# A change to a kernel

A Trainium2 kernel in Tile. Each change is traced through the code before it is run; then its result is given, and at the end why.

## The inputs

From the reference program:

~~~python
kernel_name = 'mk_adj_resnorm_d4_adj_256_2de995'
~~~

The reference program's inputs, by name, type and shape:

~~~text
x: float32 [3327, 256]
adj: int32 [3327, 3327]
L0_gnn_W_src_w: float32 [256, 256]
L0_gnn_W_src_b: float32 [256]
L0_gnn_W_tgt_w: float32 [256, 256]
L0_gnn_W_tgt_b: float32 [256]
L0_gnn_a_w: float32 [256]
L1_gnn_W: float32 [256, 256]
L1_gnn_a: float32 [512]
L2_gnn_W_fc: float32 [256, 256]
L2_gnn_b_fc: float32 [256]
L2_gnn_w_att: float32 [512]
L2_gnn_b_att: float32 []
L3_gnn_t: float32 []
L3_gnn_W1: float32 [4, 256, 64]
L3_gnn_a1: float32 [4, 128]
L3_gnn_W2: float32 [4, 256, 64]
L3_gnn_a2: float32 [4, 128]
~~~

## The kernel

This version passes the check below. Parts that the changes do not touch are left out, as marked.

~~~python
from contextlib import ExitStack
import concourse.bass as bass
import concourse.tile as tile
from concourse import mybir
from concourse.masks import make_identity
from concourse._compat import with_exitstack
F32 = mybir.dt.float32
BF16 = mybir.dt.bfloat16
I32 = mybir.dt.int32
U32 = mybir.dt.uint32
U16 = mybir.dt.uint16
AF = mybir.ActivationFunctionType
ALU = mybir.AluOpType
AX = mybir.AxisListType
PSUM = bass.MemoryType.PSUM
DRAM = bass.MemoryType.DRAM
P = 128
BANK = 512
SLOPE = 0.2
# ... lines 20 to 26 stand in the diff
LEVELS = {
    4: (56, 38, 34, 30),
    6: (56, 39, 36, 33, 31, 28),
    7: (56, 40, 37, 35, 32, 30, 28),
    9: (56, 40, 37, 35, 33, 32, 30, 29, 27),
# ... lines 32 to 38 stand in the diff
    tc: tile.TileContext,
    x: bass.AP,
    x_t: bass.AP,
    adj: bass.AP,
    adj_t: bass.AP,
    w_src_t: bass.AP,
    b_src: bass.AP,
    w_tgt_t: bass.AP,
    b_tgt: bass.AP,
# ... lines 48 to 59 left out
):
    nc = tc.nc
    n, dim = x.shape
    nt = -(-n // P)
    kc = dim // P
# ... lines 65 to 67 left out
    def rows_of(it):
        return min(P, n - it * P)
    ctx.enter_context(nc.allow_non_contiguous_dma(reason="biases as columns, weights by heads"))
    const = ctx.enter_context(tc.tile_pool(name="const", bufs=1))
    nodes = ctx.enter_context(tc.tile_pool(name="nodes", bufs=1))
    small = ctx.enter_context(tc.tile_pool(name="small", bufs=4))
    dram = ctx.enter_context(tc.tile_pool(name="dram", bufs=1, space=DRAM))
    ident = const.tile([P, P], F32, name="ident")
# ... lines 76 to 92 left out
    def copy_rows(engine, dst, src):
        rows = dst.shape[0]
        whole = rows // 16 * 16
        for lo, hi in ((0, whole), (whole, rows)):
            if lo < hi:
                engine.dma_start(dst[lo:hi], src[lo:hi])
# ... lines 99 to 102 left out
    def load_row(work, src, name, tag=None):
        size = src.shape[0]
# ... lines 105 to 118 left out
            t = work.tile([P, dim], F32, tag="spread", name="dots", bufs=4)
# ... lines 120 to 124 left out
        pn = rows_of(it)
# ... lines 126 to 165 left out
    def residual_norm(work, dst, acc, total, skip, pn):
        inv = small.tile([P, 1], F32, tag="inv", name="inv")
        nc.vector.reciprocal(inv[:pn], total[:pn])
        y = work.tile([P, dim], F32, tag="spread", name="y")
        nc.vector.scalar_tensor_tensor(
            y[:pn], acc, inv[:pn], skip, op0=ALU.mult, op1=ALU.add
        )
        norm(dst, y[:pn], pn)
    sizes = [nt // 4 + (b < nt % 4) for b in range(4)]
# ... lines 175 to 183 stand in the diff
        mv = small.tile([P, len(block), 2], F32, tag="mvs", name="mvs")
        if rows_of(block[-1]) < P:
            nc.vector.memset(mv, 1.0)
        for s, it in enumerate(block):
            pn = rows_of(it)
# ... lines 189 to 201 left out
        for s, it in enumerate(block):
# ... lines 203 to 210 left out
    def sparse0(lost):
        GROUP, TURNS, LEAD, SPREAD = 4, 22, 8, 8
        starts = [sum(SETS[:s]) for s in range(len(SETS))]
        with ExitStack() as s0:
            const0 = s0.enter_context(tc.tile_pool(name="s_const", bufs=1))
# ... lines 216 to 222 stand in the diff
                        mybir.EngineType.PE, mybir.EngineType.DVE, mybir.EngineType.Activation,
                        mybir.EngineType.Pool,
                    }
                )
            )
            w_tgt = const0.tile([P, kc, ROW], F32, name="w_tgt0")
            nc.sync.dma_start(w_tgt[:, :, :dim], w_tgt_t.rearrange("(c p) f -> p c f", p=P))
            nc.vector.memset(w_tgt[:, :, dim:], 0.0)
            a_row = load_row(const0, a_w, "a_row")
# ... lines 232 to 241 stand in the diff
                nc.vector.tensor_reduce(w_tgt[:, c, dim : dim + 1], t, axis=AX.X, op=ALU.add)
            nc.vector.tensor_scalar_mul(
                w_tgt[:, :, dim], w_tgt[:, :, dim], SLOPE
# ... lines 245 to 276 stand in the diff
                return own_d[s][at0 : at0 + P, :]
            def columns_of(it):
                pn = rows_of(it)
# ... lines 280 to 282 left out
            def project(p, xt, pn, weight, bias=None):
# ... lines 284 to 288 left out
                if bias is not None:
                    nc.tensor.matmul(
                        p[:pn, : weight.shape[2]], ones[:1, :pn], bias, start=False, stop=True
                    )
            def targets(it):
                xt, pn = columns_of(it)
                row = io0.tile([P, ROW], F32, tag="row", name="row", bufs=3)
                if pn < P:
                    nc.vector.memset(row, 0.0)
                pt = ps0.tile([P, BANK], F32, tag="acc", name="pt")
                project(pt, xt, pn, w_tgt, bt_row)
# ... lines 300 to 318 stand in the diff
                for s, size in enumerate(SETS)
            ]
# ... lines 321 to 393 stand in the diff
                            nc.vector.match_replace(
# ... lines 395 to 437 stand in the diff
                    )
                nc.vector.tensor_copy(ranks_i[:, :size], ranks[:, :size])
                placed[s] = ranks_i, payloads
                if s == 0:
                    permute(size, ranks, ranks_i, payloads)
                yield
            def permute(size, ranks, ranks_i, payloads):
                at = io0.tile([P, 2, max(SETS)], F32, tag="places", name="places", bufs=1)
                tile_i, tile_f, row_f = ranks_i[:, :size], at[:, 0, :size], at[:, 1, :size]
                nc.vector.tensor_scalar(
                    tile_i, tile_i, 7, None, op0=ALU.logical_shift_right
                )
                nc.vector.tensor_copy(tile_f, tile_i)
# ... lines 451 to 473 stand in the diff
                        pick[:, :size, None].to_broadcast([P, size, KMAX + 2]), op=ALU.mult,
                    )
                    nc.tensor.matmul(
                        sorted_ps[:, :cols], unit, moving.rearrange("p t k -> p (t k)"),
                        start=(t == 0), stop=(t == size - 1),
                    )
                lst = io0.tile([P, max(SETS), KMAX + 2], U32, tag="lst", name="lst")
# ... lines 481 to 484 left out
            def write_list(s, t):
                ranks_i, payloads = placed[s]
# ... lines 487 to 497 left out
            pens = {}
# ... lines 499 to 506 left out
            def cuts_of(kt):
                ends = list(range(0, kt, GROUP)) + [kt]
# ... lines 509 to 515 left out
            def gather_own(s, t):
                entry = held[s, t] = {"g": {}}
                lst = entry["lst"] = listed[s][:, t, :]
                own = entry["own"] = io0.tile([P, OWN], F32, tag="own", name="own_of", bufs=4)
# ... lines 520 to 523 left out
            def gather(q):
# ... lines 525 to 527 left out
                entry = held[s, t]
                g = gath.tile([P, GROUP, ROW], F32, tag=f"g{(q + SHIFT) % TURNS}", name="g")
                for k in range(k0, k1):
                    nc.gpsimd.indirect_dma_start(
                        out=g[:, k - k0, :], out_offset=None, in_=table_d[:, :],
                        in_offset=bass.IndirectOffsetOnAxis(
                            ap=entry["lst"][:, k : k + 1], axis=0
                        ),
                    )
                    if k % 2 and between:
                        between.pop(0)()
# ... lines 539 to 590 stand in the diff
                nc.vector.tensor_reduce(
                    top, sc[:, : kt + 1], axis=AX.X, op=ALU.max, negate=True
                )
                total = entry["total"] = io0.tile([P, 1], F32, tag="total", name="total", bufs=3)
                w = entry["w"] = io0.tile([P, KMAX + 1], F32, tag="w0", name="w0", bufs=3)
                nc.scalar.activation(
                    w[:, : kt + 1], sc[:, : kt + 1], AF.Exp, bias=top, accum_out=total
                )
            def combine(s, t, i):
                entry = held[s, t]
                kt, w = places[s, t], entry["w"]
                k0, k1 = cuts_of(kt)[i]
                g = entry["g"][k0]
                def scale(rows, k):
                    nc.scalar.activation(rows, rows, AF.Copy, scale=w[:, k : k + 1])
                def add_up(dst, rows, start=False, stop=False):
# ... lines 607 to 613 stand in the diff
                acc, m = entry["acc"], k1 - k0
                pairs = [g[:, k : k + 2, :dim] for k in range(0, m - 1, 2)]
                if i == 0:
                    for x, rows in enumerate(pairs):
                        add_up(acc, rows, start=x == 0)
                    add_up(acc[:, 0, :], own_row)
                else:
                    if m % 2:
                        add_up(acc[:, 1, :], g[:, m - 1, :dim])
                    for x, rows in enumerate(pairs):
                        add_up(acc, rows, stop=k1 == kt and x == len(pairs) - 1)
            def add_input(s, t):
                entry = held[s, t]
                inv = io0.tile([P, 1], F32, tag="inv0", name="inv0")
# ... lines 628 to 634 stand in the diff
                    y, entry["acc"][:, 1, :], inv, y, op0=ALU.mult, op1=ALU.add
                )
            def put_back(s, t):
                entry = held.pop((s, t))
                nc.gpsimd.indirect_dma_start(
                    out=sums_d[s][:, :],
                    out_offset=bass.IndirectOffsetOnAxis(
                        ap=entry["lst"][:, KMAX : KMAX + 1], axis=0
# ... lines 643 to 654 left out
            def settle(s):
# ... lines 656 to 667 left out
                size = SETS[s]
# ... lines 669 to 684 left out
            columns1 = const0.tile([P, EARLY], F32, name="columns1")
            rows1 = []
            turned1 = {}
            def load_next():
                nc.sync.dma_start(w1[:, :, :dim], l1_w_t.rearrange("(c p) f -> p c f", p=P))
                for v in (l1_a[dim:], l1_a[:dim]):
                    t = io0.tile([P, dim], F32, tag="minus", name="row1")
                    nc.sync.dma_start(
# ... lines 693 to 701 stand in the diff
                    nc.vector.tensor_mul(t, w1[:, c, :dim], rows1[x])
                    nc.vector.tensor_reduce(
# ... lines 704 to 710 stand in the diff
                    )
# ... lines 712 to 718 stand in the diff
                nc.scalar.activation(f[:, dim : dim + 1], last, AF.Exp)
                nc.scalar.activation(f[:, dim + 1 : dim + 2], last, AF.Exp, scale=SLOPE - 1.0)
                nc.scalar.activation(
                    columns1[:, it : it + 1], p[:, dim + 1 :], AF.Exp, scale=1.0 - SLOPE
                )
                nc.scalar.activation(f[:, :dim], p[:, :dim], AF.Copy, scale=f[:, dim : dim + 1])
                at0 = it * P
# ... lines 726 to 737 stand in the diff
            nc.vector.memset(none, 0.0)
            nc.vector.memset(none[:, dim : dim + 1], -FAR)
            nc.scalar.dma_start(table_d[0:1, :], none)
            first = neighbours(0)
# ... lines 742 to 747 stand in the diff
            ends, begins = {}, {}
            for q, (key, k0, k1) in enumerate(parts):
                if k1 == places[key]:
                    ends[q] = key
                if k0 == 0 and key[1] == 0:
                    begins[key[0]] = q
# ... lines 754 to 767 left out
            for q, key in ends.items():
                count = len(cuts_of(places[key]))
# ... lines 770 to 778 left out
            at = begins[len(SETS) - 1]
            at_step(at - 12, load_next)
            at_step(at - 6, dots_next, 0)
            at_step(at - 4, dots_next, 1)
            for s in range(len(SETS) - 1):
                for it in range(starts[s], starts[s] + SETS[s]):
                    at_step(at, turn_next, it)
                    at_step(at + 2, project_next, it)
                    at += 2
                if s == len(SETS) - 3:
# ... lines 789 to 795 stand in the diff
                at_step(at, read_lists, s)
                at -= SETS[s] // 2 + 1
# ... lines 798 to 804 stand in the diff
            done = 0
            for q in range(len(parts)):
                left = [(d, c) for d, c in owed.items() if d >= q]
                goal = max((-(-(c - done) // (d - q + 1)) for d, c in left), default=0)
                for _ in range(goal):
                    while next(ahead[0], ahead) is ahead:
                        ahead.pop(0)
# ... lines 812 to 819 left out
                if q in ends:
                    weights(*ends[q])
            for q in sorted(due):
                for what in due[q]:
                    what()
# ... lines 825 to 830 stand in the diff
                for _ in range(4):
                    yield
# ... lines 833 to 839 left out
    def dense0():
        with ExitStack() as l0:
            work = l0.enter_context(tc.tile_pool(name="work0", bufs=2))
            proj0 = l0.enter_context(tc.tile_pool(name="proj0", bufs=1))
            proj = proj0.tile([P, nt, dim], F32, name="proj")
            const0 = l0.enter_context(tc.tile_pool(name="const0", bufs=1))
            big0 = l0.enter_context(tc.tile_pool(name="big0", bufs=1))
            io0 = l0.enter_context(tc.tile_pool(name="io0", bufs=2))
            relus = l0.enter_context(tc.tile_pool(name="relus", bufs=8))
            ps_sc = l0.enter_context(tc.tile_pool(name="ps_sc", bufs=2, space=PSUM))
            ps0 = l0.enter_context(tc.tile_pool(name="ps0", bufs=1, space=PSUM))
            w_src = load_weight(work, w_src_t, 0, "w_src")
# ... lines 852 to 871 left out
                    pg = ps_sc.tile([P, BANK], F32, tag="sc", name="pg")
# ... lines 873 to 885 left out
                    pg = ps_sc.tile([P, BANK], F32, tag="sc", name="pr")
# ... lines 887 to 902 left out
            def finish0(it, z):
# ... lines 904 to 911 left out
                acc = ps0.tile([P, dim], F32, tag="acc", name="acc0")
# ... lines 913 to 916 left out
            for it in range(nt):
# ... lines 918 to 937 left out
                for lo, hi in zip(cuts, cuts[1:]):
                    width = hi - lo
                    adj_i = io0.tile([P, widest], I32, tag="adj", name="adj_i")
# ... lines 941 to 946 left out
                    sc = ps_sc.tile([P, width_sc], F32, tag="sc", name="sc")
# ... lines 948 to 959 left out
                    for q in range(G):
                        groups = [g for g in range(P // G) if g * G + q < pn]
                        for c in range(kc):
                            rs = []
                            for g in groups:
                                i = g * G + q
                                r = relus.tile([P, widest], F32, tag="relu", name="relu")
                                if turn % 8 in (1, 4, 6):
                                    nc.scalar.activation(
                                        r[:, :width], tgt_t[:, c, lo:hi], AF.Relu,
                                        bias=src[:, c, i : i + 1],
# ... lines 971 to 998 left out
    def layers(rs, early=0, rest=None):
        work = rs.enter_context(tc.tile_pool(name="work", bufs=2))
        feats = rs.enter_context(tc.tile_pool(name="feats", bufs=1))
        rates = rs.enter_context(tc.tile_pool(name="rates", bufs=1))
        edges = rs.enter_context(tc.tile_pool(name="edges", bufs=3))
        turn_p = rs.enter_context(tc.tile_pool(name="turn_p", bufs=1))
        ps = rs.enter_context(tc.tile_pool(name="ps", bufs=1, space=PSUM))
        spare = [0]
        def bank(i):
            return ps.tile([P, BANK], F32, tag=f"b{i}", name=f"acc{i}")
# ... lines 1009 to 1078 left out
                row = work.tile([P, P], F32, tag="spread", name="rate_rows", bufs=4)
# ... lines 1080 to 1101 left out
        def adjacent(j, b, first=False):
# ... lines 1103 to 1105 left out
            at = edges.tile([P, wide], BF16, tag="at", name="at")
# ... lines 1107 to 1142 left out
        def work_off(steps=1):
# ... lines 1144 to 1185 left out
                    inv = small.tile([P, 1], F32, tag="inv", name="inv")
# ... lines 1187 to 1228 left out
                o = turn_p.tile([P, pairs, wide], F32, tag="ht", name="o")
# ... lines 1230 to 1326 left out
                both = work.tile([P, 2, 2 * P], F32, tag="spread", name="both", bufs=4)
# ... lines 1328 to 1364 left out
            def load(t):
                nc.sync.dma_start(t[:, :, :dim], w.rearrange("(c p) f -> p c f", p=P))
                return load_row(work, row_src, "src", "spread"), load_row(work, row_dst, "dst", "spread")
            return load
        def load_heads(w, a):
            def load(t):
                for k in range(kc):
                    nc.sync.dma_start(
                        t[:, k, :dim].rearrange("p (h d) -> p h d", h=heads),
                        w[:, k * P : (k + 1) * P, :].rearrange("h p d -> p h d"),
                    )
                rows = []
                for s, name in enumerate(("src", "dst")):
                    r = work.tile([P, dim], F32, tag="spread", name=name, bufs=4)
                    nc.sync.dma_start(
                        r.rearrange("p (h d) -> p h d", h=heads),
                        bass.AP(
                            tensor=a.tensor, offset=a.offset + s * hd,
                            ap=[[0, P], [2 * hd, heads], [1, hd]],
                        ),
                    )
                    rows.append(r)
                return rows
# ... lines 1388 to 1402 left out
        for b, block in enumerate(blocks):
# ... lines 1404 to 1443 left out
    lost = nodes.tile([P, 2 * nt], F32, name="lost")
# ... lines 1445 to 1448 left out
    with ExitStack() as fs:
        ps_f = fs.enter_context(tc.tile_pool(name="ps_f", bufs=1, space=PSUM))
# ... lines 1451 to 1454 left out
        marks = ps_f.tile([1, 1], F32, name="marks")
        nc.tensor.matmul(marks, most[:, 0:1], most[:, 1:2], start=True, stop=True)
        marks_i = small.tile([1, 1], I32, tag="marks", name="marks_i")
# ... lines 1458 to 1509 left out
~~~

## The check

Each version is built for the chip and then run in the instruction-level simulator with its race detector on. The run must end, and the outputs must be finite and agree with the reference within bounds. A version can fail by a data race, a semaphore race, a deadlock, NaN or inf, wrong values, a read of memory that it has not written, or a refusal by the build. The simulator fills memory that was never written with NaN and refuses most reads of bytes that still belong to an earlier tile. Tile gives a tile its slot at its first write; tiles of one tag take their slots in the order in which the code first writes them, while other ready work may be reordered; a deadlock over slots is found when the kernel is built. The race detector takes semaphore waits and drains, with what follows from them, as order. Queue order serves between TensorE's matmuls and transposes, except in the row-tile case below; on another engine it does not order a compute instruction's write after an earlier compute instruction's read, whatever the distance. It also counts as data races, when nothing orders them, two engines on one PSUM bank and 32-partition quadrant, reads included; two matmuls from different row tiles of one tiling mode into one bank and quadrant; and two Pool instructions in which different Q7 cores both read or both write the same 16 partitions, the cores being counted from each operand's start partition. A wait on an engine's compute instruction covers its earlier compute instructions. Most reads of SBUF or PSUM bytes last written under another tensor's name are refused, padding included.

## Change 1, to the kernel above

~~~diff
--- before.py
+++ after.py
@@ -20,7 +20,6 @@
 EPS = 1e-5
 BIG = 1e30
 KMAX = 56
-CHUNK = 104
 FIRST = 3
 BASE = 4096
 SETS = (4, 7, 9, 6)
@@ -32,7 +31,9 @@
 }
 FAR = 1e6
 ROW = 260
-OWN = 772
+AT_X = 257
+AT_TGT = 513
+OWN = 773
 @with_exitstack
 def gat_stack(
     ctx: ExitStack,
@@ -175,9 +176,7 @@
     firsts = [sum(sizes[:b]) for b in range(4)]
     blocks = [list(range(f, f + s)) for f, s in zip(firsts, sizes)]
     wide = max(sizes) * P
-    assert nt % 2 == 0
-    halves = [(0, nt // 2 * P), (nt // 2 * P, n)]
-    wider = max(max(SETS), nt // 2) * P
+    banks_n = [(lo, min(n, lo + BANK)) for lo in range(0, n, BANK)]
     def cols_of(block):
         return block[0] * P, min(n, (block[-1] + 1) * P)
     def norms(block, ys):
@@ -216,7 +215,6 @@
             io0 = s0.enter_context(tc.tile_pool(name="s_io", bufs=2))
             gath = s0.enter_context(tc.tile_pool(name="gath", bufs=1))
             ps0 = s0.enter_context(tc.tile_pool(name="s_ps", bufs=2, space=PSUM))
-            assert max(SETS) * P <= 3 * BANK
             s0.enter_context(
                 tc.manual_schedule(
                     engines={
@@ -232,10 +230,12 @@
             bt_row = const0.tile([1, ROW], F32, name="bt_row")
             nc.vector.memset(bt_row, 0.0)
             nc.sync.dma_start(bt_row[:, :dim], b_tgt[None])
-            w_src = const0.tile([P, kc, dim], F32, name="w_src0")
-            nc.scalar.dma_start(w_src, w_src_t.rearrange("(c p) f -> p c f", p=P))
-            bs_row = const0.tile([1, dim], F32, name="bs_row")
-            nc.sync.dma_start(bs_row, b_src[None])
+            w_src = const0.tile([P, kc, dim + 1], F32, name="w_src0")
+            nc.scalar.dma_start(w_src[:, :, :dim], w_src_t.rearrange("(c p) f -> p c f", p=P))
+            nc.vector.memset(w_src[:, :, dim:], 0.0)
+            bs_row = const0.tile([1, dim + 1], F32, name="bs_row")
+            nc.vector.memset(bs_row[:, dim:], BIG)
+            nc.sync.dma_start(bs_row[:, :dim], b_src[None])
             for c in range(kc):
                 t = io0.tile([P, dim], F32, tag="minus", name="dots0")
                 nc.vector.tensor_mul(t, w_tgt[:, c, :dim], a_row)
@@ -245,32 +245,65 @@
             )
             ones = const0.tile([P, P], F32, name="ones")
             nc.vector.memset(ones, 1.0)
-            off_diag = const0.tile([P, P], F32, name="off_diag")
-            nc.vector.tensor_scalar(off_diag, ident, -1.0, 1.0, op0=ALU.mult, op1=ALU.add)
-            rev = const0.tile([P, nt * P], U16, name="rev")
-            for lo, hi in halves:
-                hi = -(-hi // P) * P
-                rev_i = io0.tile([P, nt * P // 2], I32, tag="adj_i", name="rev_i")
-                nc.gpsimd.iota(
-                    rev_i[:, : hi - lo], pattern=[[1, hi - lo]], base=BASE + lo,
-                    channel_multiplier=0,
-                )
-                nc.vector.tensor_copy(rev[:, lo:hi], rev_i[:, : hi - lo])
+            a_ps = ps0.tile([P, BANK], F32, tag="a", name="a_ps", bufs=1)
+            nc.scalar.mul(a_ps[:, :dim], a_row, 1.0 - SLOPE)
+            nc.scalar.copy(a_ps[:, dim : dim + 1], ones[:, :1])
+            raised = const0.tile([P, P], BF16, name="raised")
+            nc.vector.tensor_scalar_mul(raised, ident, float(BASE))
+            minus_one = const0.tile([P, P], BF16, name="minus_one")
+            nc.vector.tensor_scalar_mul(minus_one, ident, -1.0)
+            PIECE = 2 * BANK
+            pieces = [(lo, min(n, lo + PIECE)) for lo in range(0, n, PIECE)]
+            code = const0.tile([65, BANK], BF16, name="code")
+            nc.vector.memset(code, 0.0)
+            nc.vector.memset(code[64:65, :], 1.0)
+            for row, pattern in ((0, [[16, BANK // 16], [0, 16]]), (32, [[0, BANK // 16], [1, 16]])):
+                digit = io0.tile([P, PIECE], I32, tag="adj_i", name="digit", bufs=3)
+                nc.gpsimd.iota(digit[:33, :BANK], pattern=pattern, base=0, channel_multiplier=0)
+                nc.vector.tensor_copy(code[row : row + 1, :], digit[row : row + 1, :BANK])
+            leads = const0.tile([65, len(banks_n), P], BF16, name="leads")
+            nc.vector.memset(leads, 1.0)
+            for b, (lo, _) in enumerate(banks_n):
+                nc.vector.memset(leads[64:65, b, :], float(lo))
+            upto = const0.tile([P, P], F32, name="upto")
+            digit = io0.tile([P, PIECE], I32, tag="adj_i", name="digit", bufs=3)
+            nc.gpsimd.iota(digit[:, :P], pattern=[[1, P]], base=0, channel_multiplier=0)
+            nc.vector.tensor_copy(upto, digit[:, :P])
             own_i = const0.tile([P, nt], U32, name="own_i")
             for s, size in enumerate(SETS):
                 nc.gpsimd.iota(
                     own_i[:, starts[s] : starts[s] + size], pattern=[[P, size]], base=0,
                     channel_multiplier=1,
                 )
-            own_f = const0.tile([P, nt], F32, name="own_f")
-            nc.vector.tensor_copy(own_f, own_i)
+            marks = const0.tile([P, nt, 2], F32, name="own_marks")
+            nc.vector.tensor_copy(marks[:, :, 0], own_i)
+            minus_own = const0.tile([P, nt], F32, name="minus_own")
+            nc.vector.tensor_scalar_mul(minus_own, own_i, -1.0)
+            diag_i = const0.tile([P, nt], I32, name="diag_i")
+            nc.vector.memset(diag_i, 0)
+            for lo, hi in ((0, n // P), (n // P, nt)):
+                if lo < hi:
+                    nc.scalar.dma_start(
+                        diag_i[: min(P, n - lo * P), lo:hi],
+                        bass.AP(
+                            tensor=adj.tensor, offset=adj.offset + lo * P * (n + 1),
+                            ap=[[n + 1, min(P, n - lo * P)], [P * (n + 1), hi - lo]],
+                        ),
+                    )
+            nc.vector.tensor_copy(marks[:, :, 1], diag_i)
+            counts = const0.tile([P, nt, len(pieces) + 2], F32, name="counts")
+            nc.vector.memset(counts, 0.0)
+            nc.vector.tensor_scalar(
+                counts[:, :, len(pieces)], marks[:, :, 1], -1.0, -float(KMAX),
+                op0=ALU.mult, op1=ALU.add,
+            )
             x_t_p = x_t.rearrange("(c p) n -> p c n", p=P)
             own_d = []
             for s, size in enumerate(SETS):
                 lo, hi = starts[s] * P, min(n, (starts[s] + size) * P)
                 own_d.append(dram.tile([size * P, OWN], F32, name=f"own{s}_d"))
                 if s == 0:
-                    copy_rows(nc.gpsimd, own_d[s][: hi - lo, dim : 2 * dim], x[lo:hi, :])
+                    copy_rows(nc.gpsimd, own_d[s][: hi - lo, AT_X : AT_X + dim], x[lo:hi, :])
             def own_rows(it):
                 s = max(s for s in range(len(SETS)) if starts[s] <= it)
                 at0 = (it - starts[s]) * P
@@ -300,19 +333,20 @@
                 yield
                 nc.scalar.copy(row[:pn], pt[:pn, :ROW])
                 nc.scalar.dma_start(table_d[1 + it * P : 1 + it * P + pn, :], row[:pn])
-                nc.scalar.dma_start(own_rows(it)[:, 2 * dim :], row)
+                nc.scalar.dma_start(own_rows(it)[:, AT_TGT:], row)
                 yield
             def sources(it):
                 xt, pn = columns_of(it)
-                pss = ps0.tile([P, BANK], F32, tag="ps", name="pss", bufs=1)
+                yield
+                pss = ps0.tile([P, BANK], F32, tag="v", name="pss", bufs=3)
                 project(pss, xt, pn, w_src, bs_row)
                 yield
-                minus = io0.tile([P, dim], F32, tag="minus", name="minus")
+                minus = io0.tile([P, dim + 1], F32, tag="minus", name="minus")
                 if pn < P:
                     nc.vector.memset(minus, 0.0)
-                    nc.scalar.dma_start(own_rows(it)[pn:, dim : 2 * dim], minus[pn:])
-                nc.scalar.mul(minus[:pn], pss[:pn, :dim], -1.0)
-                nc.scalar.dma_start(own_rows(it)[:, :dim], minus)
+                    nc.scalar.dma_start(own_rows(it)[pn:, AT_X : AT_X + dim], minus[pn:, :dim])
+                nc.scalar.mul(minus[:pn], pss[:pn, : dim + 1], -1.0)
+                nc.scalar.dma_start(own_rows(it)[:, : dim + 1], minus)
                 yield
             lists_d = [
                 dram.tile([size * P, KMAX + 2], U32, name=f"lists{s}_d")
@@ -321,73 +355,85 @@
             sums_d = [
                 dram.tile([size * P, dim], F32, name=f"sums{s}_d") for s, size in enumerate(SETS)
             ]
-            len_c = nt * P // CHUNK
-            assert all((-(-hi // P) * P - lo) % CHUNK == 0 for lo, hi in halves)
+            def chunks_of(w):
+                if w == BANK:
+                    half = BANK // 2
+                    return [
+                        lambda v, lo=lo: v.rearrange("p (x i) -> p x i", x=2)[
+                            :, :, lo : min(half, lo + 52)
+                        ]
+                        for lo in range(0, half, 52)
+                    ]
+                count = -(-w // 104)
+                ends = [w * c // count for c in range(count + 1)]
+                return [lambda v, lo=lo, hi=hi: v[:, lo:hi] for lo, hi in zip(ends, ends[1:])]
+            chunks = [chunks_of(hi - lo) for lo, hi in banks_n]
+            len_c = sum(map(len, chunks))
             placed = {}
             listed = {}
+            def steps_of(s):
+                return SETS[s] * (len(banks_n) + 2) + 8
             def neighbours(s):
                 size = SETS[s]
                 keys = io0.tile([P, max(SETS)], F32, tag="keys", name="keys")
                 ranks = io0.tile([P, max(SETS)], F32, tag="ranks", name="ranks")
                 ranks_i = io0.tile([P, max(SETS)], U32, tag="ranks_i", name="ranks_i")
-                key_rows = ps0.tile([P, max(SETS) * P], F32, tag="keys", name="key_rows", bufs=1)
-                payloads = []
-                of_rows = iter(())
-                for t in range(size):
-                    it = starts[s] + t
-                    pn = rows_of(it)
-                    before, of_rows = of_rows, sources(it)
-                    cand = io0.tile([P, len_c, 8], F32, tag="cand", name="cand")
-                    sums = io0.tile([P, 4], F32, tag="sums", name="sums")
+                key_rows = io0.tile([P, max(SETS) * P], F32, tag="key_rows", name="key_rows", bufs=1)
+                payloads, loaded, cast, filled, cands, founds = [], {}, {}, {}, {}, {}
+                of_rows = {}
+                all_pieces = [(t, p) for t in range(size) for p in range(len(pieces))]
+                units = [(t, b) for t in range(size) for b in range(len(banks_n))]
+                def load(t, p):
+                    lo, hi = pieces[p]
+                    it, pn = starts[s] + t, rows_of(starts[s] + t)
+                    adj_i = loaded[t, p] = io0.tile(
+                        [P, PIECE], I32, tag="adj_i", name="adj_i", bufs=3
+                    )
+                    copy_rows(
+                        nc.sync, adj_i[:pn, : hi - lo], adj[it * P : it * P + pn, lo:hi]
+                    )
+                def convert(t, p):
+                    lo, hi = pieces[p]
+                    it, pn = starts[s] + t, rows_of(starts[s] + t)
+                    adj_b = cast[t, p] = io0.tile(
+                        [P, PIECE], BF16, tag="adj_b", name="adj_b", bufs=3
+                    )
                     if pn < P:
-                        nc.vector.memset(sums, 0.0)
-                    for b, (lo, hi) in enumerate(halves):
-                        w, padded = hi - lo, -(-(hi - lo) // P) * P
-                        adj_i = io0.tile([P, nt * P // 2], I32, tag="adj_i", name="adj_i")
-                        copy_rows(nc.sync, adj_i[:pn, :w], adj[it * P : it * P + pn, lo:hi])
-                        v = io0.tile([P, wider], U16, tag="num", name="num")
-                        if pn < P:
-                            nc.vector.memset(v, 0.0)
-                        elif w < padded:
-                            nc.vector.memset(v[:, w:padded], 0.0)
-                        nc.vector.scalar_tensor_tensor(
-                            v[:pn, :w], adj_i[:pn, :w], 0.0, rev[:pn, lo:hi],
-                            op0=ALU.not_equal, op1=ALU.mult, accum_out=sums[:pn, b : b + 1],
+                        nc.vector.memset(adj_b, 0.0)
+                    nc.scalar.activation(
+                        adj_b[:pn, : hi - lo], loaded.pop((t, p))[:pn, : hi - lo], AF.Copy,
+                        accum_out=counts[:pn, it, p : p + 1],
+                    )
+                def fill(t, b):
+                    lo, hi = banks_n[b]
+                    w, at0 = hi - lo, lo % PIECE
+                    adj_b = cast[t, lo // PIECE]
+                    v = filled[t, b] = ps0.tile([P, BANK], F32, tag="v", name="v", bufs=3)
+                    nc.tensor.matmul(v[:, :w], leads[:, b, :], code[:, :w], start=True, stop=False)
+                    own0 = (starts[s] + t) * P
+                    own = lo <= own0 < hi
+                    nc.tensor.matmul(
+                        v[:, :w], raised, adj_b[:, at0 : at0 + w], start=False, stop=not own
+                    )
+                    if own:
+                        wo = min(P, hi - own0)
+                        nc.tensor.matmul(
+                            v[:, own0 - lo : own0 - lo + wo], raised, minus_one[:, :wo],
+                            start=False, stop=True,
                         )
-                        if lo <= it * P < hi:
-                            at0 = it * P - lo
-                            own_v = v[:, at0 : at0 + P]
-                            junk = io0.tile([P, P], F32, tag="junk", name="junk")
-                            nc.vector.scalar_tensor_tensor(
-                                junk, own_v, -1.0, ident, op0=ALU.mult, op1=ALU.mult,
-                                accum_out=sums[:, 2:3],
-                            )
-                            nc.vector.tensor_mul(own_v, own_v, off_diag)
-                        chunks = padded // CHUNK
-                        spread_v = v[:, :padded].rearrange(
-                            "p (x c i) -> p c x i", x=2, i=CHUNK // 2
-                        )
-                        for c in range(chunks):
-                            if c == chunks // 2:
-                                next(of_rows if b else before, None)
-                                yield
-                            nc.vector.max(
-                                cand[:, lo // CHUNK + c, :], spread_v[:, c, :, :]
-                            )
-                        yield
-                    few = io0.tile([P, FIRST * len_c + 9], F32, tag="few", name="few")
-                    nc.vector.tensor_copy(
-                        few[:, : FIRST * len_c].rearrange("p (c f) -> p c f", f=FIRST),
-                        cand[:, :, :FIRST],
-                    )
-                    nc.vector.max(few[:, FIRST * len_c : FIRST * len_c + 8], cand[:, :, FIRST:])
-                    nc.vector.tensor_reduce(
-                        sums[:, 3:4], few[:, : FIRST * len_c + 8], axis=AX.X, op=ALU.add, negate=True
-                    )
-                    lack = few[:, FIRST * len_c + 8 :]
-                    nc.vector.tensor_reduce(lack, sums, axis=AX.X, op=ALU.add)
-                    nc.vector.tensor_scalar_min(lack, lack, float(BASE + n - 1))
-                    found = io0.tile([P, KMAX], F32, tag="found", name="found")
+                def scan(t, b):
+                    if b == 0:
+                        cands[t] = io0.tile([P, 8 + 8 * len_c], F32, tag="cand", name="cand")
+                    spread = cands[t][:, 8:].rearrange("p (f c) -> p c f", f=8)
+                    v, w = filled.pop((t, b)), banks_n[b][1] - banks_n[b][0]
+                    c0 = sum(map(len, chunks[:b]))
+                    for c, view in enumerate(chunks[b]):
+                        nc.vector.max(spread[:, c0 + c, :], view(v[:, :w]))
+                def sort(t):
+                    cand = cands.pop(t)
+                    few = cand[:, : 8 + FIRST * len_c]
+                    nc.vector.max(cand[:, :8], cand[:, 8 + FIRST * len_c :])
+                    found = founds[t] = io0.tile([P, KMAX], F32, tag="found", name="found")
                     for r in range(0, KMAX, 8):
                         nc.vector.max(found[:, r : r + 8], few)
                         if r + 8 < KMAX:
@@ -395,43 +441,83 @@
                                 out=few, in_to_replace=found[:, r : r + 8], in_values=few,
                                 imm_value=0.0,
                             )
-                    yield
-                    nc.vector.tensor_reduce(
-                        sums[:, 3:4], found, axis=AX.X, op=ALU.add, negate=True
-                    )
-                    nc.vector.tensor_reduce(lost[:, it : it + 1], sums, axis=AX.X, op=ALU.add)
+                def note(t):
+                    it, found = starts[s] + t, founds.pop(t)
                     payload = io0.tile(
                         [P, KMAX + 2], U32 if s else F32, tag=f"pay{t}", name="payload", bufs=1
                     )
                     nc.vector.tensor_scalar(
                         payload[:, :KMAX], found, 1.0 - BASE, 0.0, op0=ALU.add, op1=ALU.max
                     )
-                    nc.vector.tensor_copy(payload[:, KMAX : KMAX + 1], own_f[:, it : it + 1])
-                    nc.vector.tensor_scalar_mul(
-                        payload[:, KMAX + 1 :], sums[:, 2:3], -1.0
-                    )
+                    nc.scalar.copy(payload[:, KMAX:], marks[:, it, :])
                     payloads.append(payload)
-                    junk = io0.tile([P, P], F32, tag="junk", name="junk")
-                    count = io0.tile([P, 1], F32, tag="count", name="count")
+                    junk = io0.tile([P, KMAX], F32, tag="junk_f", name="junk")
+                    missing = counts[:, it, len(pieces) + 1 :]
                     nc.vector.tensor_scalar(
-                        junk[:, :KMAX], found, 0.0, 0.0, op0=ALU.is_gt, op1=ALU.add,
-                        accum_out=count,
-                    )
-                    nc.vector.scalar_tensor_tensor(
-                        keys[:, t : t + 1], count, 4096.0, own_f[:, it : it + 1],
-                        op0=ALU.mult, op1=ALU.subtract,
+                        junk, found, BASE - 0.5, 0.0, op0=ALU.is_lt, op1=ALU.add,
+                        accum_out=missing,
+                    )
+                def key(t):
+                    it = starts[s] + t
+                    nc.scalar.activation(
+                        keys[:, t : t + 1], counts[:, it, len(pieces) + 1 :], AF.Identity,
+                        bias=minus_own[:, it : it + 1], scale=-4096.0,
                     )
                     key_diag = io0.tile([P, P], F32, tag="key_diag", name="key_diag")
-                    nc.vector.tensor_scalar_mul(key_diag, ident, keys[:, t : t + 1])
-                    nc.tensor.matmul(
-                        key_rows[:, t * P : (t + 1) * P], ones, key_diag, start=True, stop=True
-                    )
+                    nc.scalar.activation(key_diag, ident, AF.Copy, scale=keys[:, t : t + 1])
+                    return key_diag
+                def spread_key(t, key_diag):
+                    row = ps0.tile([P, BANK], F32, tag="v", name="key_row", bufs=3)
+                    nc.tensor.matmul(row[:, :P], ones, key_diag, start=True, stop=True)
+                    return row
+                def keep_key(t, row):
+                    nc.scalar.copy(key_rows[:, t * P : (t + 1) * P], row[:, :P])
+                turning = {}
+                def turn_key(t, stage):
+                    if t < 0 or t >= size:
+                        return
+                    if stage == 0:
+                        turning[t] = key(t)
+                    elif stage == 1:
+                        turning[t] = spread_key(t, turning[t])
+                    else:
+                        keep_key(t, turning.pop(t))
+                for k in all_pieces[:3]:
+                    load(*k)
+                convert(*all_pieces[0])
+                for g in range(-2, len(units)):
+                    if g + 2 < len(units):
+                        t, b = units[g + 2]
+                        if b % 2 == 0:
+                            at = all_pieces.index((t, b // 2))
+                            if at + 1 < len(all_pieces):
+                                convert(*all_pieces[at + 1])
+                            if at + 3 < len(all_pieces):
+                                load(*all_pieces[at + 3])
+                        fill(t, b)
+                    if g >= 0:
+                        t, b = units[g]
+                        scan(t, b)
+                        if b == 0:
+                            of_rows[t] = sources(starts[s] + t)
+                            next(of_rows[t])
+                        if b in (3, 5):
+                            next(of_rows[t])
+                        if b in (1, 2, 4):
+                            turn_key(t - 1, (1, 2, 4).index(b))
+                        if b == len(banks_n) - 1:
+                            yield
+                            sort(t)
+                            yield
+                            note(t)
                     yield
-                yield
-                next(of_rows)
+                for stage in range(3):
+                    yield
+                    turn_key(size - 1, stage)
+                yield
                 yield
                 for t in range(size):
-                    junk = io0.tile([P, wider], U16, tag="num", name="junk2")
+                    junk = io0.tile([P, max(SETS) * P], U16, tag="junk_r", name="junk2", bufs=1)
                     nc.vector.tensor_scalar(
                         junk[:, : size * P], key_rows[:, : size * P], keys[:, t : t + 1], 0.0,
                         op0=ALU.is_gt, op1=ALU.add, accum_out=ranks[:, t : t + 1],
@@ -451,23 +537,20 @@
                 nc.vector.scalar_tensor_tensor(
                     row_f, tile_f, -float(P), ranks[:, :size], op0=ALU.mult, op1=ALU.add
                 )
-                nc.vector.tensor_scalar(
-                    at[:, :, :size], at[:, :, :size], float(BASE), None, op0=ALU.add
-                )
                 cols = size * (KMAX + 2)
                 assert cols <= BANK and n >= P
-                sorted_ps = ps0.tile([P, max(SETS) * P], F32, tag="keys", name="sorted", bufs=1)
+                sorted_ps = ps0.tile([P, BANK], F32, tag="v", name="sorted", bufs=3)
                 for t in range(size):
                     unit = io0.tile([P, P], F32, tag="key_diag", name="unit")
                     nc.vector.tensor_scalar(
-                        unit, rev[:, :P], row_f[:, t : t + 1], None, op0=ALU.is_equal
+                        unit, upto, row_f[:, t : t + 1], None, op0=ALU.is_equal
                     )
                     pick = io0.tile([P, max(SETS)], F32, tag="keys", name="pick")
                     nc.vector.tensor_scalar(
-                        pick[:, :size], rev[:, :size], tile_f[:, t : t + 1], None, op0=ALU.is_equal
+                        pick[:, :size], upto[:, :size], tile_f[:, t : t + 1], None, op0=ALU.is_equal
                     )
                     moving = io0.tile(
-                        [P, size, KMAX + 2], F32, tag="adj_i", name="moving"
+                        [P, size, KMAX + 2], F32, tag="moving", name="moving"
                     )
                     nc.vector.tensor_tensor(
                         moving, payloads[t][:, None, :].to_broadcast([P, size, KMAX + 2]),
@@ -539,52 +622,39 @@
                 entry["g"][k0] = g
             def lay_out(s, t):
                 entry, kt = held[s, t], places[s, t]
-                both = entry["both"] = ps0.tile([P, 2, dim], F32, tag="both", name="both")
-                nc.scalar.copy(both[:, 0, :], entry["own"][:, :dim])
-                nc.scalar.mul(both[:, 1, :], a_row, 1.0 - SLOPE)
+                minus = entry["minus"] = ps0.tile([P, BANK], F32, tag="minus", name="minus_ps")
+                nc.scalar.copy(minus[:, : dim + 1], entry["own"][:, : dim + 1])
                 if kt < KMAX:
                     at = nt + starts[s] + t
                     nc.scalar.copy(lost[:, at : at + 1], entry["lst"][:, kt : kt + 1])
             def largest(y, rows, minus_src, m):
                 nc.vector.tensor_tensor(
-                    y, rows, minus_src[:, None, :].to_broadcast([P, m, dim]), op=ALU.max
-                )
-            def weighted(y, sc, a):
+                    y, rows, minus_src[:, None, :].to_broadcast([P, m, dim + 1]), op=ALU.max
+                )
+            def weighted(y, sc):
                 nc.vector.scalar_tensor_tensor(
-                    y, y, 1.0, a, op0=ALU.mult, op1=ALU.mult, accum_out=sc
-                )
-            shares = []
-            def add_shares():
-                while shares:
-                    shares.pop(0)()
+                    y, y, 1.0, a_ps[:, : dim + 1], op0=ALU.mult, op1=ALU.mult, accum_out=sc
+                )
             def score(q):
                 (s, t), k0, k1 = parts[q]
                 entry, kt, m = held[s, t], places[s, t], k1 - k0
-                own, g = entry["own"], entry["g"][k0]
-                minus_src, a = entry["both"][:, 0, :], entry["both"][:, 1, :]
+                own, g, minus_src = entry["own"], entry["g"][k0], entry["minus"][:, : dim + 1]
                 if k0 == 0:
                     entry["sc"] = io0.tile([P, KMAX + 1], F32, tag="sc", name="sc", bufs=3)
-                    y_own = io0.tile([P, 1, dim], F32, tag="y_own", name="y_own", bufs=1)
-                    largest(y_own, own[:, None, 2 * dim : 3 * dim], minus_src, 1)
+                    y_own = io0.tile([P, 1, dim + 1], F32, tag="y_own", name="y_own", bufs=1)
+                    largest(y_own, own[:, None, AT_TGT : AT_TGT + dim + 1], minus_src, 1)
                 sc = entry["sc"]
-                y = io0.tile([P, GROUP, dim], F32, tag="y0", name="y0")
-                largest(y[:, :m, :], g[:, :m, :dim], minus_src, m)
-                add_shares()
+                y = io0.tile([P, GROUP, dim + 1], F32, tag="y0", name="y0")
+                largest(y[:, :m, :], g[:, :m, : dim + 1], minus_src, m)
                 if k0 == 0:
-                    weighted(y_own[:, 0, :], sc[:, kt : kt + 1], a)
-                    shares.append(
-                        lambda: nc.vector.scalar_tensor_tensor(
-                            sc[:, kt : kt + 1], sc[:, kt : kt + 1], pens[s][:, t : t + 1],
-                            own[:, 3 * dim : 3 * dim + 1], op0=ALU.add, op1=ALU.add,
-                        )
-                    )
+                    weighted(y_own[:, 0, :], sc[:, kt : kt + 1])
                 for i in range(m):
-                    weighted(y[:, i, :], sc[:, k0 + i : k0 + i + 1], a)
-                shares.append(
-                    lambda: nc.vector.tensor_add(sc[:, k0:k1], sc[:, k0:k1], g[:, :m, dim])
-                )
+                    weighted(y[:, i, :], sc[:, k0 + i : k0 + i + 1])
+                if k0 == 0:
+                    nc.vector.tensor_add(
+                        sc[:, kt : kt + 1], sc[:, kt : kt + 1], pens[s][:, t : t + 1]
+                    )
             def weights(s, t):
-                add_shares()
                 entry = held[s, t]
                 kt, sc = places[s, t], entry["sc"]
                 top = io0.tile([P, 1], F32, tag="top", name="top")
@@ -607,7 +677,7 @@
                     nc.tensor.matmul(dst, ident, rows, start=start, stop=stop)
                 if i == 0:
                     entry["acc"] = ps0.tile([P, 2, dim], F32, tag="acc", name="acc0")
-                    own_row = entry["own"][:, 2 * dim : 3 * dim]
+                    own_row = entry["own"][:, AT_TGT : AT_TGT + dim]
                     scale(own_row, kt)
                 for k in range(k0, k1):
                     scale(g[:, k - k0, :dim], k)
@@ -628,7 +698,7 @@
                 nc.vector.reciprocal(inv, entry["total"])
                 y = entry["y"] = io0.tile([P, dim], F32, tag="hs", name="hs")
                 nc.vector.scalar_tensor_tensor(
-                    y, entry["acc"][:, 0, :], inv, entry["own"][:, dim : 2 * dim],
+                    y, entry["acc"][:, 0, :], inv, entry["own"][:, AT_X : AT_X + dim],
                     op0=ALU.mult, op1=ALU.add,
                 )
                 nc.vector.scalar_tensor_tensor(
@@ -693,9 +763,8 @@
                         t, bass.AP(tensor=v.tensor, offset=v.offset, ap=[[0, P], [1, dim]])
                     )
                     rows1.append(t)
-                turned1["bank"] = ps0.tile(
-                    [P, max(SETS) * P], F32, tag="keys", name="early", bufs=1
-                )
+            def early_bank():
+                return ps0.tile([P, BANK], F32, tag="v", name="early", bufs=3)
             def dots_next(x):
                 for c in range(kc):
                     t = io0.tile([P, dim], F32, tag="hs", name="dots1")
@@ -704,7 +773,7 @@
                         w1[:, c, dim + x : dim + x + 1], t, axis=AX.X, op=ALU.add
                     )
             def turn_next(it):
-                bank = turned1["bank"]
+                bank = early_bank()
                 for k in range(kc):
                     nc.tensor.transpose(
                         bank[:, k * P : (k + 1) * P], h[it][:, k * P : (k + 1) * P], ident
@@ -712,7 +781,7 @@
                 ht = turned1[it] = io0.tile([P, kc, P], F32, tag="xt", name="ht1", bufs=4)
                 nc.scalar.copy(ht, bank[:, : kc * P].rearrange("p (k i) -> p k i", k=kc))
             def project_next(it):
-                ht, p = turned1.pop(it), turned1["bank"][:, BANK : BANK + dim + 2]
+                ht, p = turned1.pop(it), early_bank()[:, : dim + 2]
                 project(p, ht, P, w1)
                 f = io0.tile([P, ROW], F32, tag="row", name="feat1", bufs=3)
                 last = p[:, dim : dim + 1]
@@ -726,12 +795,12 @@
                 nc.sync.dma_start(feats_d[at0 : at0 + P, :], f[:, : dim + 2])
                 for b, block in enumerate(blocks):
                     if it == block[-1]:
-                        m, t = turned1["bank"][:, 2 * BANK : 2 * BANK + P], len(block)
+                        m, t = early_bank()[:, :P], len(block)
                         nc.tensor.matmul(
                             m[:t], columns1[:, block[0] : block[0] + t], ident, start=True,
                             stop=True,
                         )
-                        row = io0.tile([P, P], F32, tag="junk", name="rate_rows1")
+                        row = io0.tile([P, P], F32, tag="key_diag", name="rate_rows1")
                         nc.scalar.copy(row[:t], m[:t])
                         nc.sync.dma_start(rate1_d[b][:, :], row[:t])
             none = io0.tile([1, ROW], F32, tag="row", name="none", bufs=3)
@@ -742,6 +811,7 @@
             for it in range(nt):
                 for _ in targets(it):
                     pass
+                next(first, None)
                 next(first, None)
             for _ in first:
                 pass
@@ -789,7 +859,7 @@
                     at = max(at, begins[len(SETS) - 1] + 38)
             for s in range(1, len(SETS)):
                 lo, hi = starts[s] * P, min(n, (starts[s] + SETS[s]) * P)
-                copy_rows(nc.sync, own_d[s][: hi - lo, dim : 2 * dim], x[lo:hi, :])
+                copy_rows(nc.sync, own_d[s][: hi - lo, AT_X : AT_X + dim], x[lo:hi, :])
             ahead, owed, steps = [], {}, 0
             for s in range(1, len(SETS)):
                 at = begins[s] - LEAD - 2
@@ -798,7 +868,7 @@
                 for it in range(SETS[s]):
                     at_step(at, between.append, lambda s=s, it=it: write_list(s, it))
                 ahead.append(neighbours(s))
-                steps += 6 * SETS[s] + 3
+                steps += steps_of(s)
                 owed[at] = steps
             for q in range(LEAD):
                 gather(q)
@@ -825,6 +895,7 @@
                 while between:
                     between.pop(0)()
             assert not between
+            nc.vector.tensor_reduce(lost[:, :nt], counts, axis=AX.X, op=ALU.add)
             def last_group():
                 s = len(SETS) - 1
                 take(s)
~~~

### Trace

**Step 1. The diff in order.**
- `CHUNK` goes. `AT_X = 257`, `AT_TGT = 513` and `OWN = 773` come in.
- `banks_n` replaces `halves`, in slices of 512.
- `w_src` and `bs_row` gain a column, zero in the weight and `BIG` in the bias.
- New constants: `a_ps` (PSUM tag "a"), `raised`, `minus_one`, `code`, `leads`, `upto`, `marks`, `minus_own`, `diag_i`, `counts`.
- `targets` and `sources` use the new offsets. `pss` moves to tag "v" (3 buffers), and `sources` gains a first `yield`.
- `neighbours` becomes load / convert / fill / scan / sort / note, with key turning spread over steps.
- `permute` uses `upto`, and `sorted_ps` moves to "v".
- Scores use 257 columns, tag "minus" in PSUM, and `a_ps`.
- The early work takes "v" banks. Step counts go through `steps_of`. `lost[:, :nt]` is reduced at the end.

**Step 2. Sizes.** `SETS` sums to 26, so nt = 26 and n lies in 3201..3328. `banks_n` has 7 entries, the last 129 to 256 wide. `pieces` has 4, the last equal to the last bank. `counts` is [128, 26, 6]. The tests `b in (3, 5)` and `b in (1, 2, 4)` all occur within 7 banks.

**Step 3. PSUM space.** Visible tags: "acc" 2 banks, "a" 1, "v" 3, "minus" 2, in all 8. The old printed set was "ps" 1, "keys" 3 (4608 bytes), "both" 2, "acc" 2, also 8. It fits. SBUF grows by about 6 KiB net: `rev`, `num` and `few` go; `adj_b` 6144, `key_rows` 4608, `junk_r` 2304 and `moving` 4176 come. The total cannot be formed from the printed lines.

**Step 4. Are the codes exact in BF16?** Row 0 of `code` holds 0, 16, .., 496 and row 32 holds 0..15; both need at most five bits. Row 64 is 1 and the lead there is 512·b, a small multiple of a power of two. `raised` is 4096 on the diagonal. Rows 1..31 and 33..63 are zero from the memset. The sum in fp32 PSUM is column + 4096·adj, exact. The start partitions 0, 32 and 64 are legal. For the iota, 32 × 16 = 512 matches the slice.

**Step 5. Own column.** In the bank with `lo <= own0 < hi`, `raised` times `minus_one[:, :wo]` subtracts 4096 on the diagonal. It leaves the column number where the diagonal is set and a negative value otherwise; neither reaches 4096. The first matmul has `start=True` over all 128 output rows and the whole slice, so each later one adds. The skill's PSUM page states that `last_mm` has no observable effect, so columns outside the last partial matmul are complete. K = 65 starts at partition 0 and needs the full row tile, like K = 128.

**Step 6. Does nonbinary adjacency matter?** The old code used `not_equal`; the new takes the value itself. Nothing printed shows the values, but the name and the int32 mask use fit 0 and 1.

**Step 7. Candidates.** A full bank gives starts 0, 52, 104, 156, 208, so five chunks, the last 2 × 48. `spread` is f-major, so `cand[:, 8:8 + 3*len_c]` holds the first three of each chunk and the rest hold ranks 4 to 8. `sort` puts the top eight of the rest in columns 0..7. All are written before the read. Non-neighbours give found − 4095 ≤ 0, clipped to list 0; a neighbour j gives j + 1, as before.

**Step 8. Counts.** The sum per row is degree − diagonal − 56 + missing. With none lost it is 0. Rows past pn give 0 + 0 − 56 + 56 = 0, since their codes all stay under 4096. A lost neighbour makes it positive. Diagonal loads cover tiles 0..24 at 128 rows and the last at n − 3200; the memset covers the rest.

**Step 9. Keys.** −4096·missing − own is the old key less a constant, exact under 2^24. Each `key_rows` slice is written by `keep_key`: t − 1 at b = 4, and the last in the stage loop, before the rank loop.

**Step 10. Scores.** Row layout: 0..256 minus, 257..512 x, 513..772 the target row of 260. Column 256 becomes max(dot, −1e30) = dot, times the one in `a_ps`, so the separate add of `g[:, :m, dim]` is absorbed. The none row gives −1e6. Padding rows give max(·, 0), finite. Each DVE instruction has at most one PSUM tensor input (`minus_src` or `a_ps`), as the skill's PSUM page requires. `pens` lines are left out; the diagonal mark is now 1 where it was a large number, and a nonzero test would keep its meaning.

**Step 11. "adj_i" and "adj_b" slots.** Pieces 0, 1, 2 are loaded and 0 converted. At g = −2, piece 1 is converted, then piece 3 loaded into piece 0's slot, already read. Conversion of piece `at + 1` takes the slot of piece `at − 2`, whose two fills stand earlier on PE. No cycle.

**Step 12. "v" slots.** All first writes are on PE. For t ≥ 1: at b = 2, v4 is filled, v2 scanned, `key_row` takes a slot. At b = 3, v5 waits for the scan of v3, in the same step. Then `pss` finds v4, v5 and `key_row` live. Could it hang? It needs the scan of v4 (DVE) or the copy of `key_row` (ACT), both one `yield` later. The main loop's work falls between. A cycle needs a DVE instruction in that gap that waits for a PE instruction after `pss`, such as `add_input` after the last `combine`, with ACT stopped too. `goal` is at least 1 while steps are owed, so the gap holds one q at most. The lines that place `combine` and `add_input` are left out, so the cycle is not shown. At b = 4, fill 6 waits for v4 or `key_row`, released in the same step. At b = 5, `pss` is read by ACT.

**Step 13. Step count.** Yields: 7·size + 2, then 2·size, 3, 2 and 1, in all 9·size + 8, equal to `steps_of`.

**Step 14. Early work.** `rows1` holds both "minus" slots from begins[3] − 12. Set 3's last `sources` write comes about nine steps before its end, and the pace near one per q puts it earlier. Each early bank is read by ACT before long and is separately allocated. Tag "key_diag" is wide enough for `rate_rows1`.

**Step 15. Weighing.** No certain fault is found. The riskiest new access is `pss` on tag "v" at b = 3; it is released by the next step's `nc.vector.max(spread[:, c0 + c, :], view(v[:, :w]))` on v4. The leftover doubts are a slot deadlock through unseen schedule lines, then SBUF space. The forecast is a pass.

Verdict before the run: it passes the check (chance of passing: 71 in 100).

### Result

The version passed the check.

## Why change 1 passed

A near version produced NaN or inf:

~~~text
NonfiniteError: own0_d_200 has 384 nan elements, 0.3865979381443299% of the runs that the gather moves
~~~

From that version to this one:

~~~diff
--- before.py
+++ after.py
@@ -32,7 +32,7 @@
 FAR = 1e6
 ROW = 260
-AT_X = 260
-AT_TGT = 516
-OWN = 776
+AT_X = 257
+AT_TGT = 513
+OWN = 773
 @with_exitstack
 def gat_stack(
~~~

The easiest break was the layout of one own row, because the gather moves it whole into a tile of `OWN` columns.

`sources` writes `own_rows(it)[:, : dim + 1]`, columns 0 to 256. The x copies write `AT_X : AT_X + dim`, and `targets` writes `[:, AT_TGT:]` with a row of `ROW` = 260. With `AT_X = 257`, `AT_TGT = 513` and `OWN = 773` these are 0–256, 257–512 and 513–772, with no gap (257 + 256 + 260 = 773).

The near version had 260, 516 and 776, so nothing wrote columns 257 to 259. One gather takes 128 rows: 3 × 128 = 384 elements, and 384 / (128 × 776) = 0.3866 %, exactly as the message says.

The deciding rule comes from the message and the check text: memory never written holds NaN, and a gather that moves it fails, though the printed score and combine lines never use those columns. The kernel before the change had 256 + 256 + 260 = 772, also without a gap. The widening to `dim + 1` made one possible.

On a chip. No chip run of this version is shown, and a pass in the simulator leaves that open.

The trace in hindsight. Step 10 decided it: "0..256 minus, 257..512 x, 513..772 the target row" leaves no gap, but it never asked what a gap would do to a gather of the whole row.

Step 3 is false: "`moving` 4176". `permute` runs only for `s == 0`, so size is 4: 4 × 58 × 4 × 2 = 1856 bytes. Its "about 6 KiB net" becomes nearer 3.5 KiB, before any padding.

Step 11 is loose at "whose two fills": the last piece of a tile is one bank (step 2), so it has one fill. That fill too stands earlier on PE, so the conclusion holds.

Step 12 rested on left-out schedule lines, step 10 on the unprinted `pens` and step 6 on a guess about values. The pass settles the slot deadlock and SBUF space for this build. Nonbinary adjacency is not run.

To carry over. When a change widens one field of a DRAM row that is gathered whole, add up the written column ranges against the row's width: every column needs a writer, including those no later line uses.
